# Row, head and pad loads moved from the sync queue to the scalar queue behind each unit's eviction, with the sync queue left to stream statistics tiles

A Trainium2 kernel in raw Bass, reviewed for correctness before it was run.

## The reference

~~~python
import numpy as np
import jax
import jax.numpy as jnp
def _softmax(x, axis=-1):
    return jax.nn.softmax(x, axis=axis)
def _gelu(x):
    return jax.nn.gelu(x, approximate=True)
def _silu(x):
    return jax.nn.silu(x)
def _sigmoid(x):
    return jax.nn.sigmoid(x)
def _layernorm(x, axis=-1, eps=1e-5):
    m = jnp.mean(x, axis=axis, keepdims=True)
    v = jnp.var(x, axis=axis, keepdims=True)
    return (x - m) / jnp.sqrt(v + eps)
def _scatter_add(tgt, idx, src, axis=0):
    return tgt.at[idx].add(src)
def _segment_sum(src, seg, n):
    return jax.ops.segment_sum(src, seg, n)
kernel_name = 'mk_conv_preact_d2_conv_nchw8_71512b'
def setup_inputs(seed: int = 0):
    np.random.seed(seed)
    _w = jnp.asarray
    def _rec_inputs():
        import jax
        import jax.numpy as jnp
        _gk = jax.random.key(seed)
        x = -9.629e-05 + 1 * jax.random.normal(jax.random.fold_in(_gk, 1), (8, 8, 1024, 1024), jnp.float32)
        return x
    x = _rec_inputs()
    def _L0_conv_setup():
        import jax, jax.numpy as jnp
        import numpy as np
        import math
        B, C_IN, C_OUT = (32, 8, 8)
        H, W = (1024, 1024)
        KH, KW = (3, 3)
        STRIDE = 1
        PAD = 1
        key = jax.random.key(seed)
        k1, k2, k3 = jax.random.split(key, 3)
        stdv = math.sqrt(1.0 / (C_IN * KH * KW))
        x = jax.random.normal(k1, (B, C_IN, H, W), dtype=jnp.float32)
        weight = jax.random.uniform(k2, (C_OUT, C_IN, KH, KW), dtype=jnp.float32, minval=-stdv, maxval=stdv)
        bias = jax.random.uniform(k3, (C_OUT,), dtype=jnp.float32, minval=-stdv, maxval=stdv)
        return {'input': x, 'weight': weight, 'bias': bias}
    _L0_conv_all = _L0_conv_setup()
    _L0_conv_in = {k: v for k, v in _L0_conv_all.items() if k in ('weight', 'bias', )}
    del _L0_conv_all
    def _L1_conv_setup():
        import jax, jax.numpy as jnp
        import numpy as np
        key = jax.random.key(seed)
        k1, k2, k3 = jax.random.split(key, 3)
        x = jax.random.normal(k1, (16, 8, 1024, 1024), dtype=jnp.float32)
        weight = jax.random.normal(k2, (8, 8, 3, 3), dtype=jnp.float32) * 0.1
        bias = jax.random.normal(k3, (8,), dtype=jnp.float32) * 0.1
        return {'x': x, 'weight': weight, 'bias': bias}
    _L1_conv_all = _L1_conv_setup()
    _L1_conv_in = {k: v for k, v in _L1_conv_all.items() if k in ('weight', 'bias', )}
    del _L1_conv_all
    return {
        "x": x,
        "L0_conv_weight": _L0_conv_in["weight"],
        "L0_conv_bias": _L0_conv_in["bias"],
        "L1_conv_weight": _L1_conv_in["weight"],
        "L1_conv_bias": _L1_conv_in["bias"],
    }
def reference(x, L0_conv_weight, L0_conv_bias, L1_conv_weight, L1_conv_bias):
    import jax
    import jax.numpy as jnp
    def _L0_conv_ref(input, weight, bias):
        import jax, jax.numpy as jnp
        import numpy as np
        import math
        B, C_IN, C_OUT = (32, 8, 8)
        H, W = (1024, 1024)
        KH, KW = (3, 3)
        STRIDE = 1
        PAD = 1
        out = jax.lax.conv_general_dilated(input, weight, window_strides=(STRIDE, STRIDE), padding=[(PAD, PAD), (PAD, PAD)], dimension_numbers=('NCHW', 'OIHW', 'NCHW'))
        return out + bias[None, :, None, None]
    def _L1_conv_ref(x, weight, bias):
        import jax, jax.numpy as jnp
        import numpy as np
        out = jax.lax.conv_general_dilated(x, weight, window_strides=(1, 1), padding=((1, 1), (1, 1)), dimension_numbers=('NCHW', 'OIHW', 'NCHW'))
        return out + bias[None, :, None, None]
    def _gn(v, G=4, eps=1e-5):
        B_, C_, H_, W_ = v.shape
        g = v.reshape(B_, G, C_ // G, H_, W_)
        m = jnp.mean(g, axis=(2, 3, 4), keepdims=True)
        s = jnp.var(g, axis=(2, 3, 4), keepdims=True)
        return ((g - m) / jnp.sqrt(s + eps)).reshape(v.shape)
    def _ln_c(v, eps=1e-6):
        m = jnp.mean(v, axis=1, keepdims=True)
        s = jnp.var(v, axis=1, keepdims=True)
        return (v - m) / jnp.sqrt(s + eps)
    def _ln_t(v, eps=1e-5):
        m = jnp.mean(v, axis=-1, keepdims=True)
        s = jnp.var(v, axis=-1, keepdims=True)
        return (v - m) / jnp.sqrt(s + eps)
    def _to_tokens(v):
        B_, C_, H_, W_ = v.shape
        return v.reshape(B_, C_, H_ * W_).transpose(0, 2, 1)
    def _from_tokens(t, like):
        B_, C_, H_, W_ = like.shape
        return t.transpose(0, 2, 1).reshape(B_, C_, H_, W_)
    x = x + _L0_conv_ref(_gn(x), L0_conv_weight, L0_conv_bias)
    x = x + _L1_conv_ref(_gn(x), L1_conv_weight, L1_conv_bias)
    return x
_drawn_inputs = setup_inputs
def setup_inputs(seed=0):
    import zlib
    import numpy as np
    out = dict(_drawn_inputs(seed))
    spreads = {}
    factors = {}
    for name, (base, spread) in spreads.items():
        noise = np.random.default_rng([zlib.crc32(name.encode()), seed]).standard_normal(out[name].shape)
        drawn = base * np.exp(spread * noise) if base else spread * noise
        out[name] = jnp.asarray(drawn.astype(out[name].dtype))
    for name, factor in factors.items():
        out[name] = (out[name] * factor).astype(out[name].dtype)
    return out
~~~

## The kernel before

This version passed the check below.

~~~python
from contextlib import ExitStack
import concourse.bass as bass
from concourse import mybir
F32 = mybir.dt.float32
ALU = mybir.AluOpType
ACT = mybir.ActivationFunctionType
AX_X = mybir.AxisListType.X
P = 128
CH = 8
IMAGES = 8
SIDE = 1024
GROUPS = 4
GROUP_CH = CH // GROUPS
GROUP_SIZE = GROUP_CH * SIDE * SIDE
EPS = 1e-5
BANK = 512
KW = 3
ROWS = P // CH
HALF = P // 2
TILE = P // 4
BLOCKS = SIDE // ROWS
UNITS = BLOCKS // 2
TRIP = 4
TRIPS = UNITS // TRIP
SLOTS = 2 * TRIP
LAST_SLOT = SLOTS - 1
PASSES = 2 * IMAGES
WHOLE, SPLIT = range(2)
HALVES = SIDE // BANK
RING = 4
EVICTS = 3
FREE = 6
STAT_ROWS = 256
STATS = CH * SIDE // STAT_ROWS
STAT_SLOTS = 4
STAT_PARTS = STAT_ROWS * SIDE // P // BANK
PER_GROUP = STATS * STAT_PARTS // GROUPS
MID_PARTS = UNITS * 2 * HALVES
STAT_UNITS = sorted(list(range(0, 60, 2)) + [31, 33])
STAT_AHEAD = 2
assert len(STAT_UNITS) == STATS
MEETS_WHOLE = ((2, 0, 0, 2), (3, 0, 1, 1), (4, 0, 2, 0), (5, 1, 3, 0), (6, 2, 3, 0), (7, 3, 3, 0))
MEETS_MAIN = ((0, 0, 2, 0), (1, 1, 3, 0), (2, 2, 3, 0), (3, 3, 3, 0))
MEETS_ABOVE = ((2, 0, 0, 2), (3, 0, 1, 1))
BANDS = 2 * 2 * (len(MEETS_WHOLE) + len(MEETS_MAIN) + len(MEETS_ABOVE))
def stat_at(g):
    return [i for i in range(STATS) if STAT_UNITS[i] == g]
def conv_preact_blocks(nc: bass.Bass, x: bass.AP, taps: bass.AP, bias_in: bass.AP,
                       group_sums: bass.AP, out: bass.AP):
    mid = nc.dram_tensor("mid_dram", (IMAGES, SIDE * CH, SIDE), F32).ap()
    x_rows = x.rearrange("n c h w -> (n c h) w")
    x_by_row = x.rearrange("n c h w -> h n c w")
    out_by_row = out.rearrange("n c h w -> h n c w")
    with ExitStack() as ctx:
        def sb(name, shape, dt=F32):
            return ctx.enter_context(nc.sbuf_tensor(name, shape, dt))
        def sem(name):
            return ctx.enter_context(nc.semaphore(name))
        x_tile = sb("x_tile", [P, SLOTS, SIDE + 2])
        out_tile = sb("out_tile", [P, RING, 2, SIDE])
        stat_tile = sb("stat_tile", [P, STAT_SLOTS, STAT_PARTS * BANK])
        head = sb("head", [P, SIDE])
        pad_row = sb("pad_row", [P, SIDE])
        zeros = sb("zeros", [P, SIDE])
        one = sb("one", [P, TILE])
        ones = sb("ones", [P, SLOTS, 2])
        band = sb("band", [P, 2, 2, KW, TILE])
        ident = sb("ident", [P, 2, TILE])
        is_first = sb("is_first", [P, 1])
        is_above = sb("is_above", [P, 1])
        same_group = sb("same_group", [P, P])
        bias_col = sb("bias_col", [P, 2])
        own_group = sb("own_group", [P, GROUPS])
        mid_group = sb("mid_group", [P, GROUPS])
        average = sb("average", [P, P])
        wts = sb("wts", [P, 2, KW, TILE])
        plain = sb("plain", [P, KW, TILE])
        bias = sb("bias", [P, 1])
        bn_x = sb("bn_x", [P, STATS * STAT_PARTS, 6])
        bn_mid = sb("bn_mid", [P, MID_PARTS, 6])
        mv_x = sb("mv_x", [P, GROUPS, 2])
        mv_mid = sb("mv_mid", [P, 2])
        share = sb("share", [P, GROUPS])
        mean = sb("mean", [P, GROUPS])
        shift = sb("shift", [P, GROUPS])
        var = sb("var", [P, GROUPS])
        root = sb("root", [P, GROUPS])
        rstd = sb("rstd", [P, GROUPS])
        newton = sb("newton", [P, GROUPS])
        picked = sb("picked", [P, 2, GROUPS])
        own_mean = sb("own_mean", [P, 1])
        own_rstd = sb("own_rstd", [P, 1])
        taken = sb("taken", [P, 1])
        above = sb("above", [P, 1])
        conv = ctx.enter_context(nc.psum_tensor("conv", [P, 2, 2, SIDE], F32))
        setup_loaded = sem("setup_loaded")
        SETUP = 16 * (BANDS + 2)
        bands_zeroed = sem("bands_zeroed")
        constants = sem("constants")
        CONSTANTS = 1 + 6 + 2 + 2
        rows_loaded = [sem(f"rows_loaded{s}") for s in range(SLOTS)]
        head_loaded, last_pad_loaded = sem("head_loaded"), sem("last_pad_loaded")
        stored = [sem(f"stored{s}") for s in range(RING)]
        stat_loaded = [sem(f"stat_loaded{s}") for s in range(STAT_SLOTS)]
        stat_used = sem("stat_used")
        unit_begun, results_seen = sem("unit_begun"), sem("results_seen")
        sums_begun, rows_wanted = sem("sums_begun"), sem("rows_wanted")
        half_added, conv_done = sem("half_added"), sem("conv_done")
        evicted, mid_taken = sem("evicted"), sem("mid_taken")
        mean_share, mean_summed = sem("mean_share"), sem("mean_summed")
        var_share, var_summed, var_read = sem("var_share"), sem("var_summed"), sem("var_read")
        root_done = sem("root_done")
        mean_known, pad_row_filled = sem("mean_known"), sem("pad_row_filled")
        taken_known, bias_summed = sem("taken_known"), sem("bias_summed")
        pads_written, wts_ready = sem("pads_written"), sem("wts_ready")
        chain = sem("chain")
        def units_through(n, g):
            return 2 * UNITS * n + (g + 1)
        def blocks_through(n, g):
            return 16 * (2 * TRIPS * n + (g // TRIP + 1))
        def stores_before(n, g):
            return 32 * (2 * UNITS // RING * n + g // RING)
        def evicts_through(n, g, parts):
            return EVICTS * 2 * UNITS * n + (EVICTS * g + parts + FREE)
        block = ctx.enter_context(nc.Block())
        @block.sync
        def _(sp):
            def load_stat(n, i, used):
                s = i % STAT_SLOTS
                if used is not None:
                    sp.wait_ge(stat_used, used)
                    sp.sem_inc(rows_wanted)
                sp.dma_start(stat_tile[:, s],
                             x_rows[bass.ds((n * STATS + i) * STAT_ROWS, STAT_ROWS), :]
                             .rearrange("(p a) w -> p (a w)", p=P)).then_inc(stat_loaded[s], 16)
            def rows_of(layer, n, first, rows):
                if layer == 0:
                    return x_by_row[first:first + rows, bass.ds(n, 1)].rearrange("r n c w -> r (n c) w")
                return mid[bass.ds(n, 1), CH * first:CH * (first + rows), :] \
                    .rearrange("n a w -> (n a) w")
            def load_block(layer, n, b):
                first = ROWS * b + 1
                rows = ROWS - 1 if b == BLOCKS - 1 else ROWS
                sp.dma_start(x_tile[0:CH * rows, b % SLOTS, 1:SIDE + 1],
                             rows_of(layer, n, first, rows)).then_inc(rows_loaded[b % SLOTS], 16)
            def load_head(layer, n):
                sp.dma_start(head[P - CH:P, :], rows_of(layer, n, 0, 1)).then_inc(head_loaded, 16)
            def load_last_pad(layer, n):
                sp.wait_ge(pad_row_filled, 2 * n + (layer + 1))
                sp.sem_inc(rows_wanted)
                sp.dma_start(x_tile[P - CH:P, LAST_SLOT, 1:SIDE + 1], pad_row[0:CH, :]) \
                    .then_inc(last_pad_loaded, 16)
            def image(n, last_image):
                for g in range(2 * UNITS):
                    layer, u = divmod(g, UNITS)
                    if not last_image:
                        for i in stat_at(g):
                            load_stat(n + 1, i, STATS * n + (STATS + i + 1 - STAT_SLOTS))
                    sp.wait_ge(conv_done, units_through(n, g))
                    sp.sem_inc(rows_wanted)
                    if g == UNITS:
                        for s in range(RING):
                            sp.wait_ge(stored[s], stores_before(n, UNITS + s))
                            sp.sem_inc(rows_wanted)
                    if g == UNITS - TRIP:
                        for s in range(RING):
                            sp.wait_ge(stored[s], stores_before(n, UNITS - TRIP - RING + s))
                            sp.sem_inc(rows_wanted)
                    if u == 0:
                        if layer == 0:
                            sp.wait_ge(stored[0], stores_before(n, RING))
                            sp.sem_inc(rows_wanted)
                            load_head(1, n)
                        elif not last_image:
                            load_head(0, n + 1)
                    def load(to, of):
                        at = g + to
                        if at // UNITS < 2:
                            load_block(at // UNITS, n, 2 * (at % UNITS) + of)
                        elif not last_image:
                            load_block(0, n + 1, 2 * (at % UNITS) + of)
                    if (g + TRIP - 1) % UNITS == UNITS - 1:
                        load_last_pad(layer, n)
                        load(TRIP, 0)
                        sp.wait_ge(last_pad_loaded, 32 * n + 16 * (layer + 1))
                        sp.sem_inc(rows_wanted)
                        load(TRIP - 1, 1)
                    else:
                        load(TRIP - 1, 1)
                        load(TRIP, 0)
            for i in range(STAT_SLOTS):
                load_stat(0, i, None)
            for i in range(STAT_SLOTS, STATS):
                load_stat(0, i, i + 1 - STAT_SLOTS)
                if i == STATS - STAT_SLOTS:
                    load_head(0, 0)
                    for b in range(LAST_SLOT):
                        load_block(0, 0, b)
            with sp.Fori(0, IMAGES - 1) as n:
                image(n, False)
            image(IMAGES - 1, True)
            for s in range(RING):
                sp.wait_ge(stored[s], stores_before(IMAGES - 1, 2 * UNITS + s))
                sp.sem_inc(rows_wanted)
        @block.gpsimd
        def _(pool):
            pool.memset(ident[:, :, :], 0.0)
            pool.memset(is_first[:, :], 0.0)
            pool.memset(is_above[:, :], 0.0)
            pool.memset(average[:, :], 1.0 / P)
            pool.memset(one[:, :], 1.0).then_inc(constants, 1)
            made = [1]
            def alone(instruction):
                made[0] += 1
                instruction.then_inc(constants, 1)
                pool.wait_ge(constants, made[0])
            pool.wait_ge(constants, 1)
            for h in range(2):
                part = slice(HALF * h, HALF * (h + 1))
                alone(pool.affine_select(ident[part, WHOLE], one[part, :], [[-1, TILE]],
                                         ALU.is_equal, 0.0, -3 * CH, 1))
                for q, moved in ((2 * h, CH), (2 * h + 1, -3 * CH)):
                    part = slice(TILE * q, TILE * (q + 1))
                    alone(pool.affine_select(ident[part, SPLIT], one[part, :], [[-1, TILE]],
                                             ALU.is_equal, 0.0, moved, 1))
            part = slice(P - TILE, P)
            alone(pool.affine_select(is_first[part, :], one[part, 0:1], [[0, 1]],
                                     ALU.is_ge, 0.0, -3 * CH, 1))
            alone(pool.affine_select(is_above[part, :], one[part, 0:1], [[0, 1]],
                                     ALU.is_ge, 0.0, 3 * CH - 1, -1))
            pool.wait_ge(setup_loaded, SETUP)
            alone(pool.tensor_scalar(own_group[:, :], same_group[:, 0:CH:GROUP_CH],
                                     float(ROWS * GROUP_CH), 0.0, ALU.mult, ALU.add))
            alone(pool.tensor_scalar(mid_group[:, :], same_group[:, 0:CH:GROUP_CH],
                                     float(ROWS * GROUP_CH * GROUPS), 0.0, ALU.mult, ALU.add))
            def store(n, g, i):
                layer, u = divmod(g, UNITS)
                row = ROWS * (2 * u + i)
                if layer == 0:
                    to = mid[bass.ds(n, 1), CH * row:CH * (row + ROWS), :].rearrange("n a w -> (n a) w")
                else:
                    to = out_by_row[row:row + ROWS, bass.ds(n, 1)].rearrange("r n c w -> r (n c) w")
                pool.wait_ge(evicted, evicts_through(n, g, EVICTS if i else 1))
                pool.sem_inc(results_seen)
                pool.dma_start(to, out_tile[:, g % RING, i]).then_inc(stored[g % RING], 16)
            with pool.Fori(0, IMAGES) as n:
                for g in range(2 * UNITS):
                    if g % UNITS == 0:
                        pool.wait_ge(mean_known, 2 * n + (g // UNITS + 1))
                        pool.sem_inc(results_seen)
                        pool.tensor_scalar(pad_row[0:CH, :], zeros[0:CH, :], own_mean[0:CH, 0:1],
                                           None, ALU.add).then_inc(pad_row_filled, 1)
                    for i in range(2):
                        store(n, g, i)
        @block.scalar
        def _(act):
            act.dma_start(bias_col[:, :], bias_in).then_inc(setup_loaded, 16)
            act.dma_start(same_group[:, :], group_sums[:, 0, :]).then_inc(setup_loaded, 16)
            act.sem_inc(evicted, FREE)
            act.wait_ge(bands_zeroed, 1)
            def load_taps(layer, kind, start, met):
                r, lo, hi, tap = met
                act.dma_start(band[start + CH * r:start + CH * (r + 1), layer, kind, :,
                                   CH * lo:CH * (hi + 1)],
                              taps[layer, :, :, CH * tap:CH * (tap + hi - lo + 1)]) \
                   .then_inc(setup_loaded, 16)
            for layer in range(2):
                for h in range(2):
                    for met in MEETS_WHOLE:
                        load_taps(layer, WHOLE, HALF * h, met)
                    for met in MEETS_MAIN:
                        load_taps(layer, SPLIT, HALF * h, met)
                    for met in MEETS_ABOVE:
                        load_taps(layer, SPLIT, HALF * h + TILE, met)
            def evict(n, g, first_image):
                layer, u = divmod(g, UNITS)
                slot, parity = g % RING, g % 2
                act.wait_ge(conv_done, units_through(n, g))
                if g >= RING or not first_image:
                    act.wait_ge(stored[slot], stores_before(n, g))
                if layer == 0 and u >= RING:
                    act.wait_ge(mid_taken, UNITS * n + (u - RING + 1))
                if layer == 1 and u < RING:
                    act.wait_ge(mid_taken, UNITS * n + (UNITS + u - RING + 1))
                act.activation(out_tile[:, slot, 0], conv[:, parity, 0], ACT.Identity,
                               bias=bias[:, 0:1]).then_inc(evicted, 1)
                act.activation(out_tile[HALF:P, slot, 1], conv[0:HALF, parity, 1], ACT.Identity,
                               bias=bias[0:HALF, 0:1]).then_inc(evicted, 1)
                act.activation(out_tile[0:HALF, slot, 1], conv[HALF:P, parity, 1], ACT.Identity,
                               bias=bias[HALF:P, 0:1]).then_inc(evicted, 1)
            def image(n, first_image):
                for layer in range(2):
                    act.wait_ge(var_read, 2 * n + (layer + 1))
                    act.activation(root[:, :], var[:, :], ACT.Sqrt).then_inc(root_done, 1)
                    act.wait_ge(wts_ready, 2 * n + (layer + 1))
                    for u in range(UNITS):
                        evict(n, layer * UNITS + u, first_image)
            image(0, True)
            with act.Fori(1, IMAGES) as n:
                image(n, False)
        @block.tensor
        def _(pe):
            def sums(p):
                pe.wait_ge(evicted, EVICTS * UNITS * p + (FREE - EVICTS))
                pe.wait_ge(mean_share, p + 1)
                pe.sem_inc(unit_begun)
                nc.tensor.matmul(conv[:, 0, 0, 0:GROUPS], average[:, :], share[:, :], start=True,
                                 stop=True).then_inc(mean_summed, 1)
                pe.wait_ge(var_share, p + 1)
                pe.sem_inc(unit_begun)
                nc.tensor.matmul(conv[:, 0, 0, 0:GROUPS], average[:, :], share[:, :], start=True,
                                 stop=True).then_inc(var_summed, 1)
                pe.wait_ge(taken_known, p + 1)
                pe.sem_inc(unit_begun)
                for j in range(P // TILE):
                    for kw in range(KW):
                        last = nc.tensor.matmul(
                            conv[TILE * j:TILE * (j + 1), 0, 0, GROUPS:GROUPS + 1],
                            plain[0:HALF, kw], taken[0:HALF, :],
                            start=(kw == 0), stop=(kw == KW - 1))
                last.then_inc(bias_summed, 1)
            def rows_of(first, rows, slot, c, kw):
                at = c * BANK + kw
                return x_tile[first:first + rows, slot, at:at + BANK]
            def columns_of(parity, i, quarter, c):
                column = TILE * ((quarter + 2 * i) % 4)
                return conv[column:column + TILE, parity, i, c * BANK:(c + 1) * BANK]
            def whole(parity, j, c, kw):
                for i in range(2):
                    for h in range(2):
                        part = slice(HALF * h, HALF * (h + 1))
                        nc.tensor.matmul(columns_of(parity, i, 2 * h + 1, c), wts[part, WHOLE, kw],
                                         rows_of(HALF * h, HALF, 2 * j + i, c, kw),
                                         start=(kw == 0), stop=(kw == KW - 1))
            def split(parity, j, c, kw):
                first, end = c == 0 and kw == 0, c == 1 and kw == KW - 1
                for i in range(2):
                    slot = 2 * j + i
                    for h in range(2):
                        part = slice(HALF * h, HALF * h + TILE)
                        nc.tensor.matmul(columns_of(parity, i, 2 * h, c), wts[part, SPLIT, kw],
                                         rows_of(HALF * h, TILE, slot, c, kw), start=first, stop=end)
                        q = 1 if h else 3
                        part = slice(TILE * q, TILE * (q + 1))
                        above = slot if h else (slot - 1) % SLOTS
                        last = nc.tensor.matmul(columns_of(parity, i, 2 * h, 1 - c),
                                                wts[part, SPLIT, kw],
                                                rows_of(TILE * q, TILE, above, 1 - c, kw),
                                                start=first, stop=end)
                return last
            def convolve(p, t, j):
                parity = j % 2
                for i in range(2):
                    pe.wait_ge(rows_loaded[2 * j + i], 16 * (TRIPS * p + t) + 16)
                pe.wait_ge(evicted, EVICTS * (UNITS * p + TRIP * t) + (EVICTS * (j - 1) + FREE))
                pe.sem_inc(unit_begun)
                whole(parity, j, 0, 0)
                split(parity, j, 0, 0)
                whole(parity, j, 0, 1)
                split(parity, j, 0, 1)
                whole(parity, j, 0, 2)
                split(parity, j, 0, 2).then_inc(half_added, 1)
                whole(parity, j, 1, 0)
                pe.wait_ge(half_added, UNITS * p + TRIP * t + (j + 1))
                pe.sem_inc(unit_begun)
                split(parity, j, 1, 0)
                whole(parity, j, 1, 1)
                split(parity, j, 1, 1)
                whole(parity, j, 1, 2)
                last = split(parity, j, 1, 2)
                last.then_inc(conv_done, 1)
            pe.wait_ge(setup_loaded, SETUP)
            pe.wait_ge(constants, CONSTANTS)
            with pe.Fori(0, PASSES) as p:
                sums(p)
                pe.wait_ge(pads_written, p + 1)
                pe.wait_ge(wts_ready, p + 1)
                pe.sem_inc(unit_begun)
                with pe.Fori(0, TRIPS) as t:
                    for j in range(TRIP):
                        convolve(p, t, j)
        @block.vector
        def _(dve):
            AT_START, FOR_IMAGE = 1, 26
            begun, steps = [0], [0]
            def after_all(instruction):
                steps[0] += 1
                return instruction.then_inc(chain, 1)
            def wait_for_all():
                dve.wait_ge(chain, begun[0] + steps[0])
            def take_x(n, i, turn):
                s = i % STAT_SLOTS
                dve.wait_ge(stat_loaded[s], 16 * (n * (STATS // STAT_SLOTS) + turn))
                for q in range(STAT_PARTS):
                    last = dve.bn_stats(bn_x[:, i * STAT_PARTS + q, :],
                                        stat_tile[:, s, q * BANK:(q + 1) * BANK])
                last.then_inc(stat_used, 1)
            def take_mid(n, u):
                for i in range(2):
                    dve.wait_ge(evicted, evicts_through(n, u, EVICTS if i else 1))
                    for h in range(HALVES):
                        last = dve.bn_stats(bn_mid[:, (2 * u + i) * HALVES + h, :],
                                            out_tile[:, u % RING, i, h * BANK:(h + 1) * BANK])
                last.then_inc(mid_taken, 1)
            def mean_shares(layer):
                if layer == 0:
                    for g in range(GROUPS):
                        last = dve.bn_aggr(mv_x[:, g, :],
                                           bn_x[:, g * PER_GROUP:(g + 1) * PER_GROUP, :]
                                           .rearrange("p a b -> p (a b)"))
                    after_all(last)
                    wait_for_all()
                    dve.tensor_copy(share[:, :], mv_x[:, :, 0]).then_inc(mean_share, 1)
                else:
                    after_all(dve.bn_aggr(mv_mid[:, :], bn_mid[:, :, :].rearrange("p a b -> p (a b)")))
                    wait_for_all()
                    dve.tensor_scalar(share[:, :], mid_group[:, :], mv_mid[:, 0:1], None, ALU.mult) \
                       .then_inc(mean_share, 1)
            def var_shares(p, layer):
                dve.wait_ge(mean_summed, p + 1)
                after_all(dve.tensor_copy(mean[:, :], conv[:, 0, 0, 0:GROUPS]))
                wait_for_all()
                if layer == 0:
                    after_all(dve.tensor_tensor(shift[:, :], mv_x[:, :, 0], mean[:, :], ALU.subtract))
                else:
                    after_all(dve.tensor_scalar(shift[:, :], mean[:, :], mv_mid[:, 0:1], None,
                                                ALU.subtract))
                wait_for_all()
                after_all(dve.tensor_tensor(shift[:, :], shift[:, :], shift[:, :], ALU.mult))
                wait_for_all()
                if layer == 0:
                    dve.tensor_tensor(share[:, :], shift[:, :], mv_x[:, :, 1], ALU.add) \
                       .then_inc(var_share, 1)
                else:
                    dve.scalar_tensor_tensor(share[:, :], shift[:, :], mv_mid[:, 1:2],
                                             mid_group[:, :], ALU.add, ALU.mult) \
                       .then_inc(var_share, 1)
            def variance(p):
                dve.wait_ge(var_summed, p + 1)
                dve.tensor_scalar(var[:, :], conv[:, 0, 0, 0:GROUPS], EPS, None, ALU.add) \
                   .then_inc(var_read, 1)
            def make_weights(p, layer):
                dve.tensor_tensor(picked[:, 0], own_group[:, :], mean[:, :], ALU.mult)
                dve.wait_ge(root_done, p + 1)
                after_all(dve.reciprocal(rstd[:, :], root[:, :]))
                wait_for_all()
                dve.tensor_reduce(own_mean[:, :], picked[:, 0], AX_X, ALU.add).then_inc(mean_known, 1)
                after_all(dve.tensor_tensor(newton[:, :], rstd[:, :], rstd[:, :], ALU.mult))
                wait_for_all()
                after_all(dve.tensor_tensor(newton[:, :], newton[:, :], var[:, :], ALU.mult))
                wait_for_all()
                dve.tensor_scalar(taken[:, :], own_mean[:, :], -1.0, None, ALU.mult)
                after_all(dve.tensor_scalar(newton[:, :], newton[:, :], -0.5, 1.5, ALU.mult, ALU.add))
                wait_for_all()
                after_all(dve.tensor_tensor(rstd[:, :], rstd[:, :], newton[:, :], ALU.mult))
                wait_for_all()
                after_all(dve.tensor_tensor(picked[:, 1], own_group[:, :], rstd[:, :], ALU.mult))
                wait_for_all()
                after_all(dve.tensor_reduce(own_rstd[:, :], picked[:, 1], AX_X, ALU.add))
                wait_for_all()
                dve.tensor_scalar(plain[:, :, :], band[:, layer, WHOLE], own_rstd[:, 0:1], None,
                                  ALU.mult).then_inc(taken_known, 1)
                after_all(dve.tensor_scalar(wts[:, :, :, :], band[:, layer], own_rstd[:, 0:1], None,
                                            ALU.mult))
                wait_for_all()
                dve.tensor_tensor(wts[:, :, 1], wts[:, :, 1], ident[:, :], ALU.add)
            def write_pads(p):
                part = slice(P - TILE, P)
                dve.tensor_tensor(above[:, :], own_mean[:, :], is_above[:, :], ALU.mult)
                dve.tensor_scalar(x_tile[:, :, 0:SIDE + 2:SIDE + 1], ones[:, :, :],
                                  own_mean[:, 0:1], None, ALU.mult)
                after_all(dve.engine_nop())
                wait_for_all()
                dve.wait_ge(head_loaded, 16 * (p + 1))
                dve.tensor_scalar(x_tile[part, LAST_SLOT, 1:SIDE + 1], head[part, :],
                                  is_first[part, 0:1], above[part, 0:1], ALU.mult, ALU.add) \
                   .then_inc(pads_written, 1)
            def make_bias(p, layer):
                dve.wait_ge(bias_summed, p + 1)
                dve.tensor_scalar(bias[:, :], conv[:, 0, 0, GROUPS:GROUPS + 1],
                                  bias_col[:, layer:layer + 1], None, ALU.add).then_inc(wts_ready, 1)
            def sums_of(n, layer):
                p = 2 * n + layer
                mean_shares(layer)
                var_shares(p, layer)
                variance(p)
                make_weights(p, layer)
                write_pads(p)
                make_bias(p, layer)
            def image(n, last_image):
                begun[0] = FOR_IMAGE * n + AT_START
                steps[0] = 0
                dve.wait_ge(stat_used, STATS * n + STATS)
                dve.sem_inc(sums_begun)
                sums_of(n, 0)
                for g in range(2 * UNITS):
                    if g == UNITS:
                        dve.wait_ge(mid_taken, UNITS * n + UNITS)
                        dve.sem_inc(sums_begun)
                        sums_of(n, 1)
                    if g < UNITS:
                        take_mid(n, g)
                    if not last_image:
                        for i in stat_at(g - STAT_AHEAD):
                            take_x(n + 1, i, i // STAT_SLOTS + 1)
                assert steps[0] == FOR_IMAGE, steps
            after_all(dve.memset(band[:, :, :, :, :], 0.0))
            wait_for_all()
            dve.engine_nop().then_inc(bands_zeroed, 1)
            dve.memset(head[:, :], 0.0)
            dve.memset(zeros[:, :], 0.0)
            dve.memset(ones[:, :, :], 1.0)
            with dve.Fori(0, STATS // STAT_SLOTS) as k:
                for s in range(STAT_SLOTS):
                    dve.wait_ge(stat_loaded[s], 16 * (k + 1))
                    for q in range(STAT_PARTS):
                        last = dve.bn_stats(
                            bn_x[:, bass.ds(k * (STAT_SLOTS * STAT_PARTS) + (s * STAT_PARTS + q), 1), :]
                            .rearrange("p a b -> p (a b)"),
                            stat_tile[:, s, q * BANK:(q + 1) * BANK])
                    last.then_inc(stat_used, 1)
            dve.wait_ge(setup_loaded, SETUP)
            dve.wait_ge(constants, CONSTANTS)
            with dve.Fori(0, IMAGES - 1) as n:
                image(n, False)
            image(IMAGES - 1, True)
def _taps(weight, np):
    return np.transpose(np.asarray(weight)[:, :, ::-1, :], (1, 3, 2, 0)).reshape(CH, KW, -1)
def _group_sums(np):
    channel, row = np.arange(P) % CH, np.arange(P) // CH
    same = (channel[:, None] // GROUP_CH) == (channel[None, :] // GROUP_CH)
    inner = (row >= 1) & (row <= ROWS - 2)
    parts = (same / (ROWS * GROUP_CH), same * inner[:, None] / GROUP_SIZE,
             same * (row == 0)[:, None] / GROUP_SIZE,
             same * (row == ROWS - 1)[:, None] / GROUP_SIZE)
    return np.ascontiguousarray(np.stack(parts, axis=1), dtype=np.float32)
def kernel(x, L0_conv_weight, L0_conv_bias, L1_conv_weight, L1_conv_bias):
    import numpy as np
    import concourse.bacc as bacc
    from concourse.bass_utils import run_bass_kernel_spmd
    biases = np.stack([np.asarray(L0_conv_bias), np.asarray(L1_conv_bias)], axis=1)
    arrays = {
        "x_dram": np.ascontiguousarray(x),
        "taps_dram": np.ascontiguousarray(np.stack([_taps(L0_conv_weight, np),
                                                    _taps(L1_conv_weight, np)])),
        "bias_dram": np.ascontiguousarray(np.tile(biases, (ROWS, 1))),
        "group_sums_dram": _group_sums(np),
    }
    nc = bacc.Bacc("TRN2", target_bir_lowering=False, num_devices=1)
    args = [nc.dram_tensor(name, a.shape, mybir.dt.from_np(a.dtype), kind="ExternalInput").ap()
            for name, a in arrays.items()]
    out = nc.dram_tensor("out_dram", (IMAGES, CH, SIDE, SIDE), F32, kind="ExternalOutput").ap()
    conv_preact_blocks(nc, *args, out)
    result = run_bass_kernel_spmd(nc, [arrays], core_ids=[0])
    return result.results[0]["out_dram"]
~~~

## The change

The convolution's input loads (row blocks, the head row and the last pad row) are now issued by the scalar engine, right after it evicts the unit whose slots they reuse. Its existing wait on `conv_done` then also serves the loads. The sync engine keeps only the statistics tiles, those of the next image paced by `conv_done` and `stat_used`, so neither stream queues behind the other. The layer-1 head load moves to unit 4, where the store it needs has already been waited for, and the memset of `head` moves ahead of `bands_zeroed`.

~~~diff
--- before.py
+++ after.py
@@ -103,9 +103,10 @@
         stored = [sem(f"stored{s}") for s in range(RING)]
         stat_loaded = [sem(f"stat_loaded{s}") for s in range(STAT_SLOTS)]
         stat_used = sem("stat_used")
         unit_begun, results_seen = sem("unit_begun"), sem("results_seen")
-        sums_begun, rows_wanted = sem("sums_begun"), sem("rows_wanted")
+        sums_begun = sem("sums_begun")
+        rows_wanted, rows_asked = sem("rows_wanted"), sem("rows_asked")
         half_added, conv_done = sem("half_added"), sem("conv_done")
         evicted, mid_taken = sem("evicted"), sem("mid_taken")
         mean_share, mean_summed = sem("mean_share"), sem("mean_summed")
         var_share, var_summed, var_read = sem("var_share"), sem("var_summed"), sem("var_read")
@@ -132,77 +133,22 @@
                     sp.sem_inc(rows_wanted)
                 sp.dma_start(stat_tile[:, s],
                              x_rows[bass.ds((n * STATS + i) * STAT_ROWS, STAT_ROWS), :]
                              .rearrange("(p a) w -> p (a w)", p=P)).then_inc(stat_loaded[s], 16)
-            def rows_of(layer, n, first, rows):
-                if layer == 0:
-                    return x_by_row[first:first + rows, bass.ds(n, 1)].rearrange("r n c w -> r (n c) w")
-                return mid[bass.ds(n, 1), CH * first:CH * (first + rows), :] \
-                    .rearrange("n a w -> (n a) w")
-            def load_block(layer, n, b):
-                first = ROWS * b + 1
-                rows = ROWS - 1 if b == BLOCKS - 1 else ROWS
-                sp.dma_start(x_tile[0:CH * rows, b % SLOTS, 1:SIDE + 1],
-                             rows_of(layer, n, first, rows)).then_inc(rows_loaded[b % SLOTS], 16)
-            def load_head(layer, n):
-                sp.dma_start(head[P - CH:P, :], rows_of(layer, n, 0, 1)).then_inc(head_loaded, 16)
-            def load_last_pad(layer, n):
-                sp.wait_ge(pad_row_filled, 2 * n + (layer + 1))
-                sp.sem_inc(rows_wanted)
-                sp.dma_start(x_tile[P - CH:P, LAST_SLOT, 1:SIDE + 1], pad_row[0:CH, :]) \
-                    .then_inc(last_pad_loaded, 16)
-            def image(n, last_image):
-                for g in range(2 * UNITS):
-                    layer, u = divmod(g, UNITS)
-                    if not last_image:
-                        for i in stat_at(g):
-                            load_stat(n + 1, i, STATS * n + (STATS + i + 1 - STAT_SLOTS))
-                    sp.wait_ge(conv_done, units_through(n, g))
+            def image(n):
+                for i in range(STATS):
+                    sp.wait_ge(conv_done, units_through(n, STAT_UNITS[i] - 1) if STAT_UNITS[i] else
+                               2 * UNITS * n + 1)
                     sp.sem_inc(rows_wanted)
-                    if g == UNITS:
-                        for s in range(RING):
-                            sp.wait_ge(stored[s], stores_before(n, UNITS + s))
-                            sp.sem_inc(rows_wanted)
-                    if g == UNITS - TRIP:
-                        for s in range(RING):
-                            sp.wait_ge(stored[s], stores_before(n, UNITS - TRIP - RING + s))
-                            sp.sem_inc(rows_wanted)
-                    if u == 0:
-                        if layer == 0:
-                            sp.wait_ge(stored[0], stores_before(n, RING))
-                            sp.sem_inc(rows_wanted)
-                            load_head(1, n)
-                        elif not last_image:
-                            load_head(0, n + 1)
-                    def load(to, of):
-                        at = g + to
-                        if at // UNITS < 2:
-                            load_block(at // UNITS, n, 2 * (at % UNITS) + of)
-                        elif not last_image:
-                            load_block(0, n + 1, 2 * (at % UNITS) + of)
-                    if (g + TRIP - 1) % UNITS == UNITS - 1:
-                        load_last_pad(layer, n)
-                        load(TRIP, 0)
-                        sp.wait_ge(last_pad_loaded, 32 * n + 16 * (layer + 1))
-                        sp.sem_inc(rows_wanted)
-                        load(TRIP - 1, 1)
-                    else:
-                        load(TRIP - 1, 1)
-                        load(TRIP, 0)
+                    load_stat(n + 1, i, STATS * n + (STATS + i + 1 - STAT_SLOTS))
             for i in range(STAT_SLOTS):
                 load_stat(0, i, None)
             for i in range(STAT_SLOTS, STATS):
                 load_stat(0, i, i + 1 - STAT_SLOTS)
-                if i == STATS - STAT_SLOTS:
-                    load_head(0, 0)
-                    for b in range(LAST_SLOT):
-                        load_block(0, 0, b)
             with sp.Fori(0, IMAGES - 1) as n:
-                image(n, False)
-            image(IMAGES - 1, True)
+                image(n)
             for s in range(RING):
                 sp.wait_ge(stored[s], stores_before(IMAGES - 1, 2 * UNITS + s))
-                sp.sem_inc(rows_wanted)
         @block.gpsimd
         def _(pool):
             pool.memset(ident[:, :, :], 0.0)
             pool.memset(is_first[:, :], 0.0)
@@ -271,9 +217,57 @@
                     for met in MEETS_MAIN:
                         load_taps(layer, SPLIT, HALF * h, met)
                     for met in MEETS_ABOVE:
                         load_taps(layer, SPLIT, HALF * h + TILE, met)
-            def evict(n, g, first_image):
+            def rows_of(layer, n, first, rows):
+                if layer == 0:
+                    return x_by_row[first:first + rows, bass.ds(n, 1)].rearrange("r n c w -> r (n c) w")
+                return mid[bass.ds(n, 1), CH * first:CH * (first + rows), :] \
+                    .rearrange("n a w -> (n a) w")
+            def load_block(layer, n, b):
+                first = ROWS * b + 1
+                rows = ROWS - 1 if b == BLOCKS - 1 else ROWS
+                act.dma_start(x_tile[0:CH * rows, b % SLOTS, 1:SIDE + 1],
+                             rows_of(layer, n, first, rows)).then_inc(rows_loaded[b % SLOTS], 16)
+            def load_head(layer, n):
+                act.dma_start(head[P - CH:P, :], rows_of(layer, n, 0, 1)).then_inc(head_loaded, 16)
+            def load_last_pad(layer, n):
+                act.wait_ge(pad_row_filled, 2 * n + (layer + 1))
+                act.sem_inc(rows_asked)
+                act.dma_start(x_tile[P - CH:P, LAST_SLOT, 1:SIDE + 1], pad_row[0:CH, :]) \
+                    .then_inc(last_pad_loaded, 16)
+            def load_next(n, g, last_image):
+                layer, u = divmod(g, UNITS)
+                if g == UNITS:
+                    for s in range(RING):
+                        act.wait_ge(stored[s], stores_before(n, UNITS + s))
+                        act.sem_inc(rows_asked)
+                if g == UNITS - TRIP:
+                    for s in range(RING):
+                        act.wait_ge(stored[s], stores_before(n, UNITS - TRIP - RING + s))
+                        act.sem_inc(rows_asked)
+                if layer == 1 and u == 0 and not last_image:
+                    load_head(0, n + 1)
+                if layer == 0 and u == RING:
+                    act.wait_ge(stored[0], stores_before(n, RING))
+                    act.sem_inc(rows_asked)
+                    load_head(1, n)
+                def load(to, of):
+                    at = g + to
+                    if at // UNITS < 2:
+                        load_block(at // UNITS, n, 2 * (at % UNITS) + of)
+                    elif not last_image:
+                        load_block(0, n + 1, 2 * (at % UNITS) + of)
+                if (g + TRIP - 1) % UNITS == UNITS - 1:
+                    load_last_pad(layer, n)
+                    load(TRIP, 0)
+                    act.wait_ge(last_pad_loaded, 32 * n + 16 * (layer + 1))
+                    act.sem_inc(rows_asked)
+                    load(TRIP - 1, 1)
+                else:
+                    load(TRIP - 1, 1)
+                    load(TRIP, 0)
+            def evict(n, g, first_image, last_image):
                 layer, u = divmod(g, UNITS)
                 slot, parity = g % RING, g % 2
                 act.wait_ge(conv_done, units_through(n, g))
                 if g >= RING or not first_image:
@@ -287,18 +281,23 @@
                 act.activation(out_tile[HALF:P, slot, 1], conv[0:HALF, parity, 1], ACT.Identity,
                                bias=bias[0:HALF, 0:1]).then_inc(evicted, 1)
                 act.activation(out_tile[0:HALF, slot, 1], conv[HALF:P, parity, 1], ACT.Identity,
                                bias=bias[HALF:P, 0:1]).then_inc(evicted, 1)
-            def image(n, first_image):
+                load_next(n, g, last_image)
+            def image(n, first_image=False, last_image=False):
                 for layer in range(2):
                     act.wait_ge(var_read, 2 * n + (layer + 1))
                     act.activation(root[:, :], var[:, :], ACT.Sqrt).then_inc(root_done, 1)
                     act.wait_ge(wts_ready, 2 * n + (layer + 1))
                     for u in range(UNITS):
-                        evict(n, layer * UNITS + u, first_image)
-            image(0, True)
-            with act.Fori(1, IMAGES) as n:
-                image(n, False)
+                        evict(n, layer * UNITS + u, first_image, last_image)
+            load_head(0, 0)
+            for b in range(LAST_SLOT):
+                load_block(0, 0, b)
+            image(0, first_image=True)
+            with act.Fori(1, IMAGES - 1) as n:
+                image(n)
+            image(IMAGES - 1, last_image=True)
         @block.tensor
         def _(pe):
             def sums(p):
                 pe.wait_ge(evicted, EVICTS * UNITS * p + (FREE - EVICTS))
@@ -503,12 +502,12 @@
                     if not last_image:
                         for i in stat_at(g - STAT_AHEAD):
                             take_x(n + 1, i, i // STAT_SLOTS + 1)
                 assert steps[0] == FOR_IMAGE, steps
+            dve.memset(head[:, :], 0.0)
             after_all(dve.memset(band[:, :, :, :, :], 0.0))
             wait_for_all()
             dve.engine_nop().then_inc(bands_zeroed, 1)
-            dve.memset(head[:, :], 0.0)
             dve.memset(zeros[:, :], 0.0)
             dve.memset(ones[:, :, :], 1.0)
             with dve.Fori(0, STATS // STAT_SLOTS) as k:
                 for s in range(STAT_SLOTS):
~~~

## The check

The check is the build for the chip, then a run in the instruction-level simulator with its race detector on. The run must end, and the outputs must be finite and agree with the reference within bounds. The ways it can end:

A. it passes
B. a data race: two accesses to the same memory (SBUF, PSUM or DRAM) that nothing orders, a PSUM bank conflict among them
C. a semaphore race: a wait that different increments can meet, or an increment or clear that is not ordered with a wait and can change what the wait sees
D. deadlock or hang: instructions wait on each other for ever, whether the build finds the cycle, the simulator stops, or the run times out
E. NaN or inf turns up in an output or on the way
F. wrong values: finite, but they differ from the reference by more than the check allows
G. a read of memory that was never written or still holds another tile's data, or an access out of bounds
H. the build refuses the kernel: no space, an operand or instruction that the hardware rules do not allow, or a check of the builder such as low-precision accumulation
I. the chip stops the program with an error

## The review, before the run

**x_tile slots (most at risk).** After unit g, `load_next` writes blocks 2g+7 and 2g+8, which land in slots (2g−1)%8 and 2g%8. Unit g is the last reader of both, the first of them through `above`. The order is the PE's `last.then_inc(conv_done, 1)`, then `act.wait_ge(conv_done, units_through(n, g))` in `evict`, then three activations, then the DMA.

The old code had a dedicated `sp.wait_ge(conv_done...)` plus `sp.sem_inc(rows_wanted)` directly before the loads. The new code relies on a wait whose next instruction, for units 0..3 of image 0, is an activation. If that wait rode on the activation alone and the sequencer ran ahead to the DMA, block 7 would race unit 0's read of slot 7. As written, the wait precedes the DMA in ACT's program order, so the load is ordered. This is the place that deserves the least trust.

**rows_loaded.** Each slot gets one 16-increment per trip, and PE waits for `16 * (TRIPS * p + t) + 16`. Unit g needs block 2g, issued after evict g−4, and block 2g+1, issued after evict g−3. PE itself needs evictions only through g−2, so there is no cycle. Blocks 0..6 are preloaded and block 7 follows unit 0.

**Image ends.** At g=60..63 the next-image loads are blocks 0..6, skipped for `last_image`. `image(0)`, `Fori(1, IMAGES - 1)` and `image(IMAGES - 1)` cover all eight images once.

**mid in DRAM.**
- At g=28 the waits are `stored[s]` ≥ 32·(16n+6), which means units 0..23 are stored. Loads at g=28..31 read layer-1 blocks 0..6, that is rows up to 112, all inside units 0..3.
- At g=32 the waits are 32·(16n+8), which covers all of layer 0.
- Each unit's stores on a slot are issued only after `evict` has waited for the slot's previous unit's stores. Partial DMA increments therefore cannot meet these waits early.

**head.**
- The memset now precedes the band memset, whose completion gates `bands_zeroed`. ACT waits for that before `load_taps` and `load_head(0, 0)`. In-order completion on the vector engine is already relied on for `picked`.
- `load_head(1, n)` at u=4 needs unit 0 stored, and both `evict` and the explicit wait ask for 32·(16n+1).
- The earlier head read precedes `wts_ready`, which ACT has waited for. `head_loaded` reaches 16(p+1) one load at a time.

**Last pad.** `pad_row_filled` is raised at the start of the layer. The pad goes to partitions 120..127 of slot 7. ACT waits for `last_pad_loaded` = 32n+16(layer+1) before block 63 is issued, so PE's wait on `rows_loaded[7]` covers the pad as well. Pool's next refill of `pad_row` comes after that convolution.

**Deadlock on ACT.** ACT now blocks on `stored`, `pad_row_filled` and `last_pad_loaded`. Each depends only on evictions already issued, on Pool work from the start of the layer, or on ACT's own DMA. The Sqrt for layer 1 follows `load_next` of unit 31, which needs nothing from layer 1.

**Statistics on SP.**
- Tile i for image n+1 waits for `conv_done` of unit STAT_UNITS[i]−1, or of unit 0 for the first tile. It then waits for `stat_used` = 32n+32+i−3.
- The vector engine takes it at g = STAT_UNITS[i]+2, by when those convolutions are finished. The last take is at g=60.
- The SP loop runs n=0..6, which loads images 1..7.

**Setup.** There are 48 tap loads plus 2, so 50·16 = 800 = `SETUP`, all issued before any blocking wait other than `bands_zeroed`.

**Other.** `rows_asked` and `rows_wanted` are never waited on, and each has one incrementing engine. SP's final `stored` waits remain. PSUM use, matmul flags, weights, shapes and numerics are untouched. ACT may issue hardware-generated DMAs as SP may, per the Trainium skill's "DMA: Bandwidth & Descriptors".

Chances: A 0.69, B 0.16, C 0.03, D 0.04, E 0.01, F 0.03, G 0.01, H 0.02, I 0.01.

Forecast: A

## The result

The version passed the check. It also gave the right result on a Trainium2 chip.

## An earlier try

An earlier version of this change failed with a data race:

~~~text
RaceCondition: Single-core race (core 0)
WRITE(head) without proper synchronization with prior op WRITE(head) which is DVE instruction #3, but this WRITE is only synchronized with DVE instructions through #2. The current op is SDMA packets on HWDGE queue of Activation (qActDynamicHW) engines 0,1,2,3,4,5,6,7 (#50 on engine 0).
Prior Instruction I-4661 : DVE Memset out=[dt.float32@head_set:[[1024, 128], [1, 1024]]] mode=Const constant=0 
Current Instruction I-1925 : ACT DMACopy out=[dt.float32@head_set+122880:[[1024, 8], [1, 1024]]] in=[dt.float32@x_dram_set:[[1048576, 8], [1, 1024]]] queue=qActDynamicHW mode=Copy oob_is_err=True cce_op=AluOpType.bypass single_packet=False ant_dge_precooked=True  update:S[head_loaded]+=16
~~~

From that version to this one:

~~~diff
--- before.py
+++ after.py
@@ -503,10 +503,10 @@
                         for i in stat_at(g - STAT_AHEAD):
                             take_x(n + 1, i, i // STAT_SLOTS + 1)
                 assert steps[0] == FOR_IMAGE, steps
+            dve.memset(head[:, :], 0.0)
             after_all(dve.memset(band[:, :, :, :, :], 0.0))
             wait_for_all()
             dve.engine_nop().then_inc(bands_zeroed, 1)
-            dve.memset(head[:, :], 0.0)
             dve.memset(zeros[:, :], 0.0)
             dve.memset(ones[:, :, :], 1.0)
             with dve.Fori(0, STATS // STAT_SLOTS) as k:
~~~

## Why

**`head` at start-up.** This is the one place the earlier try settles. There `dve.memset(head[:, :], 0.0)` stood after `dve.engine_nop().then_inc(bands_zeroed, 1)`. The detector reported ACT's DMA into `head` against that memset, with ACT "only synchronized with DVE instructions through #2" and the memset #3.

Before the move, `load_head(0, 0)` ran on SP after the tile with i = 28. For that tile `sp.wait_ge(stat_used, used)` has used = 25. The vector engine raises `stat_used` only after the memset, so the memset was ordered by a wait meant for statistics slots. ACT's only early wait on the vector engine is `act.wait_ge(bands_zeroed, 1)`.

Now the head memset precedes the band memset. The band memset raises `chain`, `wait_for_all()` waits for it, and only then does the nop raise `bands_zeroed`. That one line is the whole difference between the race and the pass. A late memset could have put zeros over row 0 of the first image (not run).

**`x_tile` slots.** After unit g, `load_next` writes slots (2g−1)%8 and 2g%8. Unit g is their last reader, the first of them through `above`. `last.then_inc(conv_done, 1)` sits on the unit's last matmul, and `evict` runs `act.wait_ge(conv_done, units_through(n, g))` before `load_next`. Calling `load_next` ahead of that wait would let block 7 overwrite slot 7 while unit 0 still reads it (not run).

**Later `head` loads.** PE waits for `pads_written` before it convolves, so `conv_done` also shows that `write_pads` has read the old head. The layer-1 head is loaded at u = 4, behind a wait for both of unit 0's stores; row 0 is in the first. `stores_before(n, RING)` is 32·(16n+1), the same number that `evict` asked for at that unit. Loading at u = 0 with no wait would read row 0 of `mid` before its store is ordered (not run).

**`mid` in DRAM.** At g = 28 the waits are 32·(16n+6), so units 0 to 23 are stored. Loads at g = 28 to 31 fetch layer-1 blocks 0 to 6, up to row 112, which is unit 3. At g = 32 the waits are 32·(16n+8), which is all of layer 0. ACT's own `evict` waits already cover units 0 to 23 by g = 28, so the first group adds little on this engine.

**Last pad.** ACT waits for `last_pad_loaded` = 32n + 16·(layer+1) before it issues block 63, so PE's wait on `rows_loaded[7]` also covers partitions 120 to 127. Pool refills `pad_row` for layer 1 after `mean_known`. That needs unit 31's eviction, which ACT issues after its pad wait at g = 28.

**No cycle.** ACT's new waits depend on stores of units it has already evicted, on Pool's fill at the start of the layer, or on its own DMA. In layer 1 its `mid_taken` target is at most 32n+32, which is complete before the layer's sums. On SP's queue the waits on `conv_done` and `stat_used` hold up only statistics tiles, and each tile waits for the convolution of an earlier unit than the one at which the vector engine takes it.

**Not settled.** Apart from the head order, no run shown here varied any of these orders, so the remaining arguments rest on reading the code and on one simulator pass and one chip run. The runs show nothing about speed.

## On a chip

The version also gave the right result on a Trainium2 chip, but one right run does not show that no timing could break it. One open point is whether ACT's sequencer always holds a DMA behind a `conv_done` wait that an activation follows: the Trainium skill's "Advanced Engine Details and Errata" has engine instructions wait for their semaphores after they are queued, and nothing shown says how this wait is emitted.

## The review in hindsight

The forecast was right. The deciding step is the one on `head`: "The memset now precedes the band memset, whose completion gates `bands_zeroed`." The earlier try failed at exactly this line order. The support given, in-order completion as used for `picked`, is a true precedent in the code.

There are two weak spots, and neither changes the forecast. The review treated the head move briefly and did not say which order the move had removed, namely SP's wait for `stat_used` ≥ 25 ahead of `load_head(0, 0)`.

It also wrote that the vector engine takes a statistics tile at a point "by when those convolutions are finished". In layer 1 there is no `take_mid`, so the vector engine can get there first and simply wait on `stat_loaded`. That is harmless, because ACT and PE need nothing further from it in that layer.

## What to carry to other kernels

When a DMA moves from one engine's queue to another, list every earlier wait on the old queue, including waits meant for other buffers, and find what on the new queue replaces each. An initial memset is easily ordered by such a borrowed wait. Check also that the signal is raised only once the write it has to cover has completed: here one memset on the wrong side of the signalling nop was the difference between a race and a pass.
